# A change to a kernel

A Trainium2 kernel in Tile. Each change is traced through the code before it is run; then its result is given, and at the end why.

## The inputs

From the reference program:

~~~python
kernel_name = 'mk_pixart_seq_d1_seqx_r4_5fe24f'
~~~

The reference program's inputs, by name, type and shape:

~~~text
x: float32 [16, 256, 256]
cond_1024: float32 [16, 256]
ctx_1024: float32 [16, 256, 256]
L0_xcond_W_mod: float32 [256, 1536]
L0_xcond_b_mod: float32 [1536]
L0_xcond_W_qkv: float32 [256, 768]
L0_xcond_b_qkv: float32 [768]
L0_xcond_W_proj: float32 [256, 256]
L0_xcond_b_proj: float32 [256]
L0_xcond_W_qc: float32 [256, 256]
L0_xcond_b_qc: float32 [256]
L0_xcond_W_kvc: float32 [256, 512]
L0_xcond_b_kvc: float32 [512]
L0_xcond_W_cproj: float32 [256, 256]
L0_xcond_b_cproj: float32 [256]
L0_xcond_W_mlp1: float32 [256, 1024]
L0_xcond_b_mlp1: float32 [1024]
L0_xcond_W_mlp2: float32 [1024, 256]
L0_xcond_b_mlp2: float32 [256]
~~~

## The kernel

This version passes the check below. Parts that the changes do not touch are left out, as marked.

~~~python
from collections import defaultdict
from itertools import islice, zip_longest
from contextlib import ExitStack
import concourse.bass as bass
import concourse.tile as tile
from concourse import mybir
from concourse.masks import make_identity
from concourse._compat import with_exitstack
F32 = mybir.dt.float32
F32R = mybir.dt.float32r
AF = mybir.ActivationFunctionType
ALU = mybir.AluOpType
AX = mybir.AxisListType
P = 128
EPS = 1e-6
@with_exitstack
def pixart_block(
    ctx: ExitStack,
    tc: tile.TileContext,
    x, cond, ctxt,
    W_mod, b_mod, W_qkv, W_proj, b_proj, W_qc, W_kvc,
    W_cproj, b_cproj, W_mlp1, W_mlp2, b_mlp2, bias_rows,
    out,
):
    nc = tc.nc
    B, N, H = x.shape
    NH = 16
    HD = H // NH
    SCALE = HD ** -0.5
    NT = N // P
    KC = H // P
    MLP = W_mlp1.shape[1]
    NF = MLP // P
    class InOrder:
        def __init__(self, eng, on):
            self.eng, self.on = eng, on
        def __getattr__(self, op):
            f = getattr(self.eng, op)
            def issue(*a, **k):
                i = f(*a, **k)
                return tc.keep_in_program_order(i) if self.on else i
            return issue
    E_ = {'M': ((-17, -12, -5, -1, 1), (0, 3, 4, 7, 9), (8, 11, 13, 15)), 'LN': {'s': 'pool', 'c': 'pool', 'q': 'pool'}, 'ON': (1, 1, 1), 'H': (7, 11, 14, 15), 'AP': 23, 'DV': (0, 1), 'HP': (1, 0, 2), 'W1P': [(-9, 3), (-8, 3), (-7, 3), (-6, 3), (-4, 5), (-4, 7), (-3, 1), (-3, 5)], 'W2P': [(-4, 7), (-3, 2), (-3, 4), (-3, 6), (-3, 7), (-2, 2), (-2, 4), (-2, 6), (-1, 0), (-1, 1)], 'PRE': 'z0qp z0kp load ld2 ld3 rest one0 silu b12 brow L0a turn L0b b1 L0d scale hik lok T0t z1kp b2 shift T0h T0l ldm hiq loq hiv b1 K0a K0m L1a L1b lov L2a L2b bk z1qa bq K0h K0x K0ya L1e K0l K0s Q0a Q0m Q0h Q0x Q0ya T1t Q0l Q0s T1h V0a V0b T1l bv L2c L3a L3b L3p L3c K1a K1b', 'SL': {(-1, 0): 'Q1a Q1b K1x K1y K1l K1s', (-1, 1): 'T2t T2h T2p V1a Q1x Q1y Q1l Q1s', (-1, 2): 'V1b cpm2', (-1, 3): 'rest z2ka', (-1, 4): 'M0 rest one1 ld4', (-1, 5): 'K2a vone', (-1, 6): 'K2m z2qa', (-1, 7): 'rest c1 one2', (0, 0): 'cpm0 b3 rest', (0, 1): 'rest', (0, 4): 'rest', (1, 0): 'rest', (1, 2): 'rest', (1, 4): 'rest'}}
    PE = InOrder(nc.tensor, True)
    ACT, DVE, POOL, SP = (InOrder(e, True) for e in (nc.scalar, nc.vector, nc.gpsimd, nc.sync))
    const = ctx.enter_context(tc.tile_pool(name="const", bufs=1))
    work = ctx.enter_context(tc.tile_pool(name="work", bufs=2))
    dram = ctx.enter_context(tc.tile_pool(name="dram", bufs=2, space=bass.MemoryType.DRAM))
    psum = ctx.enter_context(tc.tile_pool(name="psum", bufs=2, space=bass.MemoryType.PSUM))
    LONG, SHORT = "gen", "tr"
    ps_turn = [0]
    def ps_gen(name, tag=None):
        if tag is None and ps_turn[0] is not None:
            ps_turn[0] ^= 1
            tag = (SHORT, LONG)[ps_turn[0]]
        tag = tag or SHORT
        return psum.tile([P, 512], F32, tag=tag, name=name, bufs=2)
    wz = const.tile([P, P], F32, name="wz")
    DVE.memset(wz, 0.0)
    ident = const.tile([P, P], F32, name="ident")
    make_identity(nc, ident)
    mhalf = const.tile([P, 2], F32, name="mhalf")
    POOL.memset(mhalf, -0.5)
    big = [const.tile([P, 2, 8, N], F32R, name=f"big{i}") for i in range(3)]
    vts = [const.tile([P, NT, NH, 32], F32, name=f"v{i}") for i in range(3)]
    wself = const.tile([P, 16, H], F32R, name="wself")
    ones = const.tile([8, N], F32, name="ones")
    DVE.memset(ones, 1.0)
    BMOD, BQKV, BQC, BKVC, BM1 = 0, 12, 18, 20, 24
    ct_ = work.tile([B, 2, H], F32, tag="qkh", name="c_sb", bufs=3)
    c_sb, th = ct_[:, 0], ct_[:, 1]
    SP.dma_start(c_sb, cond)
    X = {}
    def tok(ap, b):
        return ap[b].rearrange("(t p) h -> p t h", p=P)
    def load_x(b):
        X[b] = work.tile([P, NT, H], F32, tag="x", name=f"x_{b}", bufs=6)
        SP.dma_start(X[b], tok(x, b))
    brow = const.tile([32, P], F32, name="brow")
    def stage(w_ap, c0, name, tag="pt", bufs=5, t=None, q=SP):
        if t is None:
            t = work.tile([P, KC, H], F32, tag=tag, name=name, bufs=bufs)
        q.dma_start(t, w_ap[:, c0:c0 + H].rearrange("(k p) c -> p k c", p=P))
        return t
    def apart(w):
        return w.rearrange("p k (q c) -> p k c q", c=KC)
    def chunks_of(w):
        return w.rearrange("p k (c q) -> p k c q", c=KC)
    def split(hi, lo, src, eng=POOL, hp=0):
        (DVE, POOL, ACT)[E_['HP'][hp]].tensor_copy(hi, src) if E_['HP'][hp] < 2 else ACT.copy(hi, src)
        eng.tensor_tensor(lo, src, hi, ALU.subtract)
    def stage_rows(t, w_ap):
        for i in range(4):
            r = i % 2 * P + i // 2 * 64
            SP.dma_start(t[32 * i:32 * i + 32], w_ap[r:r + 64].rearrange("(g q) c -> q g c", q=32))
    def wtile(name, c):
        return [const.tile([P, KC, c], F32R, name=f"{name}{s}") for s in ("h", "l")]
# ... lines 98 to 100 left out
    cpT = const.tile([P, 12, B], F32, name="cpT")
    bqkv = const.tile([P, 6, B], F32, name="bqkv")
    sc1 = const.tile([P, 2, 2, B], F32, name="sc1")
    bT = const.tile([P, 32], F32, name="bT")
    bP = const.tile([P, 2, 2, KC], F32, name="bP")
    sT = const.tile([P, KC, B], F32, name="sT")
    cb = const.tile([P, H], F32, name="cb")
    gd = dram.tile([B, 4, H], F32, name="gd", bufs=1)
    cd = dram.tile([1, H], F32, name="cd", bufs=1)
    st = psum.tile([P, 2, 512], F32, tag="st", name="st", bufs=1)
    sp = psum.tile([P, 2, 512], F32, tag="s", name="s", bufs=1)
    spots = []
    def cols(dst, src, rhs, bias, name, stack=False, more=0.0):
        pst = st[:, len(spots) % 2, 2 * B * len(spots):]
        spots.append(name)
        n = 0
        for w in src:
            for t in range(w.shape[2] // P):
                for k in range(KC):
                    PE.matmul(pst[:, n * B:(n + 1) * B], w[:, k, t::2] if stack else w[:, k, t * P:(t + 1) * P], rhs[:, k],
                              start=(k == 0), stop=(k == KC - 1))
                n += 1
        DVE.scalar_tensor_tensor(dst, pst[:, :n * B].rearrange("p (n b) -> p n b", b=B), more,
                                 bias.unsqueeze(2).to_broadcast([P, n, B]), ALU.add, ALU.add)
    def busy(n, where):
        for _ in range(n):
            PE.matmul(where[:, :P], wz, wz, start=True, stop=True)
    ts = [work.tile([P, 2, KC, H], F32, tag="pt", name=f"wf{i}", bufs=5) for i in range(3)]
    wm0, wm1, wk, wq, wv = (ts[i // 2][:, i % 2] for i in range(5))
    dummy = const.tile([P, 2], F32, name="dummy")
    def f_load():
        X[0] = work.tile([P, NT, H], F32, tag="x", name="x_0", bufs=6)
        ACT.dma_start(X[0], tok(x, 0))
        for i, r in enumerate((BQKV, BQC)):
            ACT.dma_start(bP[:, i], bias_rows[r:r + 4].rearrange("(s r) (q c) -> (r q) s c", r=2, c=KC))
        stage(W_mod, H, "", t=wm1)
        SP.dma_start(brow, bias_rows)
        stage(W_qkv, H, "", t=wk)
        stage(W_mod, 0, "", t=wm0)
        stage(W_qkv, 0, "", t=wq)
        load_x(1)
        stage(W_qkv, 2 * H, "", t=wv)
    def f_silu():
        ACT.activation(dummy, mhalf, AF.Tanh)
        ACT.activation(th, c_sb, AF.Tanh, scale=0.5)
        DVE.scalar_tensor_tensor(th, th, 1.0, c_sb, ALU.add, ALU.mult)
    def f_turn():
        pst = st[:, 1, 480:]
        for k in range(KC):
            PE.transpose(pst[:, k * B:(k + 1) * B], th[:, k * P:(k + 1) * P], ident[:B, :B])
        ACT.mul(sT.rearrange("p k b -> p (k b)"), pst[:, :KC * B], 0.5)
    def f_brow():
        pst = sp[:, 1, :32]
        PE.transpose(pst[:, :32], brow, ident[:32, :32])
        ACT.copy(bT, pst[:, :32])
    def f_scale():
        cols(sc1[:, 0], [wm1], sT, bT[:, BMOD + 2:BMOD + 4], "scale", more=1.0)
    def f_shift():
        cols(cpT[:, 0:2], [wm0], sT, bT[:, BMOD:BMOD + 2], "shift")
    def f_b(i):
        w = (wq, wk, wv)[i]
        cols(bqkv[:, 2 * i:2 * i + 2], [w], cpT, bP[:, 0, i] if i < 2 else bT[:, BQKV + 4:BQKV + 6],
             "b" + "qkv"[i], i < 2)
    def f_hi(i):
        src, dst = (wq, wk, wv)[i], (Wq, Wk, Wv)[i][0]
        if i < 2:
            src, dst = apart(src), chunks_of(dst)
        ACT.copy(dst, src)
    def f_lo(i):
        w = (Wq, Wk, Wv)[i]
        if i < 2:
            POOL.tensor_tensor(chunks_of(w[1]), apart((wq, wk)[i]), chunks_of(w[0]), ALU.subtract)
        else:
            POOL.tensor_tensor(w[1], wv, w[0], ALU.subtract)
    def f_mod_load():
        for k, w in ((0, wm0), (2, wm1)):
            stage(W_mod, (3 + k // 2) * H, "", t=w)
    def f_mod(k):
        pst = ps_gen(f"cpm{k}", SHORT)
        for n in range(KC):
            for i in range(KC):
                PE.matmul(pst[:, n * B:(n + 1) * B], (wm0, wm1)[k // 2][:, i, n * P:(n + 1) * P], sT[:, i],
                          start=(i == 0), stop=(i == KC - 1))
        DVE.tensor_tensor(cpT[:, 6 + k:8 + k], pst[:, :KC * B].rearrange("p (n b) -> p n b", b=B),
                          bT[:, BMOD + 6 + k:BMOD + 8 + k].unsqueeze(2).to_broadcast([P, KC, B]), ALU.add)
        if k:
            DVE.tensor_scalar(sc1[:, 1], cpT[:, 8:10], 1.0, None, ALU.add)
    def setup_rest():
        gb = work.tile([B, 2, 2, H], F32, tag="pt", name="gb", bufs=5)
        gA, bb = gb[:, 0], gb[:, 1]
        bc = const.tile([1, H], F32, name="bc")
# ... lines 192 to 216 left out
        cs = work.tile([1, H], F32, tag="xg", name="cs")
# ... lines 218 to 236 left out
    def layernorm(src, name):
        o = Box()
        def stats():
            o.st = work.tile([P, NT, 6], F32, tag="bnst", bufs=4, name=f"st_{name}")
            for t in range(NT):
                DVE.bn_stats(o.st[:, t], src()[:, t])
        def rstd(power=True):
            o.mv = work.tile([P, NT, 2], F32, tag="bnmv", bufs=4, name=f"mv_{name}")
            for t in range(NT):
                DVE.bn_aggr(o.mv[:, t], o.st[:, t])
            o.rs = work.tile([P, NT], F32, tag="rstd", bufs=4, name=f"rs_{name}")
            if power:
                o.pow()
        def pow():
            POOL.tensor_scalar(o.rs, o.mv[:, :, 1], EPS, None, ALU.add)
            POOL.tensor_tensor(o.rs, o.rs, mhalf, ALU.pow)
        def apply(eng=E_['LN'].get(name[0])):
            o.xn = work.tile([P, NT, H], F32, tag="xn", name=f"xn_{name}", bufs=3)
            if eng == "act":
                nb = work.tile([P, NT], F32, tag="rstd", name=f"nb_{name}", bufs=4)
# ... lines 257 to 265 left out
        def apply_half(t):
            if t == 0:
                o.xn = work.tile([P, NT, H], F32, tag="xn", name=f"xn_{name}", bufs=3)
                POOL.tensor_scalar(o.xn[:, t], src()[:, t], o.mv[:, t, 0:1], o.rs[:, t:t + 1],
                                   ALU.subtract, ALU.mult)
            else:
                ACT.activation(o.xn[:, t], src()[:, t], AF.Identity, bias=o.nb[:, t:t + 1],
                               scale=o.rs[:, t:t + 1])
        def apply_bias():
            o.nb = work.tile([P, NT], F32, tag="rstd", name=f"nb_{name}", bufs=4)
            DVE.scalar_tensor_tensor(o.nb, o.mv[:, :, 0], -1.0, o.rs, ALU.mult, ALU.mult)
        o.apply_half, o.apply_bias = apply_half, apply_bias
        def stat(t):
            if t == 0:
                o.st = work.tile([P, NT, 6], F32, tag="bnst", bufs=4, name=f"st_{name}")
            DVE.bn_stats(o.st[:, t], src()[:, t])
        o.steps, o.pow, o.stat = [stats, rstd, apply], pow, stat
        return o
    def transposed(src, name, scale=None, pool=False):
        o = Box()
        def place():
            o.ps = ps_gen(f"psT_{name}", SHORT)
        def turn(fs=range(KC)):
            if len(fs) == KC:
                place()
            for f in fs:
                for t in range(NT):
                    PE.transpose(o.ps[:, f * N + t * P:f * N + (t + 1) * P],
                                 src()[:, t, f * P:(f + 1) * P], ident)
        def high():
            hi = work.tile([P, KC, N], F32R, tag="xTh", name=f"xTh_{name}", bufs=4)
            lo = work.tile([P, KC, N], F32R, tag="xTl", name=f"xTl_{name}", bufs=4)
            o.xT = (hi, lo)
            if scale is None:
                ACT.copy(hi.rearrange("p k n -> p (k n)"), o.ps)
            else:
                for f in range(KC):
                    ACT.activation(hi[:, f], o.ps[:, f * N:(f + 1) * N], AF.Identity, scale=scale[f])
        def low():
            hi, lo = o.xT
            if scale is None:
                DVE.tensor_tensor(lo.rearrange("p k n -> p (k n)"), o.ps,
                                  hi.rearrange("p k n -> p (k n)"), ALU.subtract)
            else:
                for f in range(KC):
                    DVE.scalar_tensor_tensor(lo[:, f], o.ps[:, f * N:(f + 1) * N], scale[f],
                                             hi[:, f], ALU.mult, ALU.subtract)
        def full():
            o.y = work.tile([P, KC, N], F32, tag="y", name=f"y_{name}", bufs=1)
            if scale is None:
                ACT.copy(o.y.rearrange("p k n -> p (k n)"), o.ps)
            else:
                for f in range(KC):
                    ACT.activation(o.y[:, f], o.ps[:, f * N:(f + 1) * N], AF.Identity, scale=scale[f])
        def rest_pool():
            hi, lo = o.xT
            POOL.tensor_tensor(lo, o.y, hi, ALU.subtract)
        def low_pool():
            full()
            rest_pool()
# ... lines 326 to 328 left out
        o.turn, o.high, o.low = turn, high, low_pool if pool else low
        return o
    def mm3(dst, W, f, xT):
        n = 0
        for k in range(KC):
            for a, b in ((W[0], xT[0]), (W[0], xT[1]), (W[1], xT[0])):
                PE.matmul(dst, a[:, k, f * P:(f + 1) * P], b[:, k],
                          start=(n == 0), stop=(n == 3 * KC - 1))
                n += 1
    def mm3_tok(dst, xT, t, W, kn=KC, start=True, stop=True):
        n = 0
        for k in range(kn):
            for a, b in ((xT[0], W[0]), (xT[0], W[1]), (xT[1], W[0])):
                PE.matmul(dst, a[:, k, t * P:(t + 1) * P], b[:, k],
                          start=(start and n == 0), stop=(stop and n == 3 * kn - 1))
                n += 1
    def lane(o, half):
        rows = slice(half * 64, half * 64 + 64)
        for low in (False, True):
# ... lines 348 to 361 left out
    def lanes(x, y):
        if x:
            x.ps, x.fresh = ps_gen(f"ps_{x.name}", LONG), True
        return zip_longest(*(lane(o, half) for half, o in enumerate((x, y)) if o))
    def run(steps, n=12):
        for _ in islice(steps, n):
            pass
    def to_stack(W, src, bias, dst, which, name):
# ... lines 370 to 372 left out
        def first():
            o.ps = ps_gen(f"ps_{name}", LONG)
            mm3(o.ps[:, 0:N], W, 0, src.xT)
        def third():
            mm3(o.ps[:, N:], W, 1, src.xT)
        def second():
            third()
            high()
        def high():
            o.hi = work.tile([P, KC, N], F32R, tag="qkh", name=f"h_{name}", bufs=3)
            for f in range(KC):
                ACT.activation(o.hi[:, f], o.ps[:, f * N:(f + 1) * N], AF.Identity, bias=bias[f])
        def low():
            o.lo = work.tile([P, KC, N], F32R, tag="qkl", name=f"l_{name}", bufs=3)
            for f in range(KC):
                DVE.scalar_tensor_tensor(o.lo[:, f], o.ps[:, f * N:(f + 1) * N], bias[f], o.hi[:, f],
                                         ALU.add, ALU.subtract)
        def low_pool():
            o.lo = work.tile([P, KC, N], F32R, tag="qkl", name=f"l_{name}", bufs=3)
            y = work.tile([P, KC, N], F32, tag="y", name=f"y_{name}", bufs=1)
            for f in range(KC):
                ACT.activation(y[:, f], o.ps[:, f * N:(f + 1) * N], AF.Identity, bias=bias[f])
            POOL.tensor_tensor(o.lo, y, o.hi, ALU.subtract)
        def send(part, q=SP):
            row = (0, 3 - lo_row, lo_row)[part]
            q.dma_start(dst[row:row + 4 * 31 + 1:4].bitcast(F32), (o.hi if part < 2 else o.lo).bitcast(F32))
# ... lines 399 to 402 left out
        o.high, o.low = high, low
        o.send_high = lambda: [send(part) for part in range(2)]
        o.send_low = lambda: send(2)
        o.steps = [first, second]
# ... lines 407 to 410 left out
        def first():
            o.ps = ps_gen(f"psv_{name}", SHORT)
            mm3_tok(o.ps[:, 0:H], src.xT, 0, W)
        def second():
            mm3_tok(o.ps[:, H:], src.xT, 1, W)
            keep()
        def keep():
            ACT.copy(vt[:, :, :, 0:2 * HD:2], o.ps.rearrange("p (t h i) -> p t h i", t=NT, h=NH))
        o.steps = [first, second]
# ... lines 420 to 422 left out
    G = {}
    X2d = dram.tile([B, N, H], F32, name="x2d", bufs=1)
    def load(u):
        if u.kind == "s":
            load_x(u.b)
        else:
            u.ct = work.tile([P, NT, H], F32, tag="c", name=f"c_{u.b}")
            SP.dma_start(u.ct, tok(ctxt, u.b))
    def bc_t(ap):
        return ap.unsqueeze(1).to_broadcast([P, NT, H])
    def build_pre(u):
        b = u.b
        u.mx = None
        if u.kind == "s":
            ln = layernorm(lambda: X[b], f"s{b}")
            u.ln = [ln]
            T = transposed(lambda: ln.xn, f"s{b}", [sc1[:, 0, f, b:b + 1] for f in range(KC)])
            u.T = [T]
            u.K = to_stack(Wk, T, [bqkv[:, 2 + f, b:b + 1] for f in range(KC)], u.k, 1, f"k{b}")
            u.Q = to_stack(Wq, T, [bqkv[:, f, b:b + 1] for f in range(KC)], u.q, 0, f"q{b}")
            u.V = to_v(Wv, T, u.v, f"s{b}")
        else:
            lc = layernorm(lambda: u.ct, f"c{b}")
            lx = layernorm(lambda: X1[b], f"q{b}")
            u.ln = [lc, lx]
            Tc = transposed(lambda: lc.xn, f"c{b}", pool=True)
            Tx = transposed(lambda: lx.xn, f"q{b}", pool=True)
            u.T = [Tc, Tx]
            u.K = to_stack(Wkc, Tc, [bP[:, 1, 1, f:f + 1] for f in range(KC)], u.k, 1, f"kc{b}")
            u.Q = to_stack(Wqc, Tx, [bP[:, 1, 0, f:f + 1] for f in range(KC)], u.q, 0, f"qc{b}")
            u.V = to_v(Wvc, Tc, u.v, f"c{b}")
    def build_post(u):
        b, name = u.b, f"{u.kind}{u.b}"
        W = Wp if u.kind == "s" else Wcp
        o = Box()
        def begin():
            if u.kind == "c":
                return
            G[b] = work.tile([P, 2, H], F32, tag="g", name=f"g_{b}", bufs=3)
            SP.dma_start(G[b].rearrange("p a h -> p (a h)"),
                         gd[b, 0:2].rearrange("a h -> (a h)").partition_broadcast(P))
        def gate():
            if u.kind == "c":
                return
            o.xg = work.tile([P, NT, H], F32, tag="xg", name=f"xg_{b}")
            POOL.tensor_tensor(o.xg, X[b], bc_t(G[b][:, 1]), ALU.add)
        def pull_sums(G):
            if G == 0:
                o.U = work.tile([P, KC, N], F32, tag="U", name=f"U_{name}")
                o.S = work.tile([P, 32], F32, tag="S", name=f"S_{name}")
            SP.dma_start(o.S[64 * G:64 * G + 64], u.oT[1:98:32, G])
        def pull_values(G):
            SP.dma_start(o.U[64 * G:64 * G + 64], u.oT[0:P - 1:2, G])
        def pull(G):
            pull_sums(G)
            pull_values(G)
        o.pull_sums, o.pull_values = pull_sums, pull_values
        def recip():
            DVE.reciprocal(o.S, o.S)
        def spread():
            o.rd = dram.tile([2, 4, 2 * N], F32, tag="rd", name=f"rd_{name}")
            SP.dma_start(o.rd, o.S)
        def back():
            o.R = work.tile([P, KC, N], F32, tag="R", name=f"R_{name}", bufs=1)
            SP.dma_start(o.R, o.rd.rearrange("g h n -> (g h) n").unsqueeze(1).to_broadcast([8, HD, 2 * N]))
        def norm(eng=POOL):
            eng.tensor_tensor(o.U, o.U, o.R, ALU.mult)
        aT = Box()
        def high(eng=POOL):
            aT.xT = [work.tile([P, KC, N], F32R, tag=f"xT{c}", name=f"xT{c}_a{name}", bufs=4) for c in "hl"]
            eng.tensor_copy(aT.xT[0], o.U)
        def low(eng=POOL):
            eng.tensor_tensor(aT.xT[1], o.U, aT.xT[0], ALU.subtract)
        def proj(t, tag=LONG):
            if t == 0:
                o.ps = ps_gen(f"psP_{name}", tag)
            mm3_tok(o.ps[:, t * H:(t + 1) * H], aT.xT, t, W)
        def end():
            t1 = work.tile([P, NT, H], F32, tag="t1", name=f"t1_{name}")
            o.t1 = t1
            ACT.copy(t1.rearrange("p t h -> p (t h)"), o.ps)
        def add():
            t1 = o.t1
            if u.kind == "s":
                POOL.tensor_tensor(t1, t1, bc_t(G[b][:, 0]), ALU.mult)
                X1[b] = work.tile([P, NT, H], F32, tag="x1", name=f"x1_{b}", bufs=6)
                POOL.tensor_tensor(X1[b], o.xg, t1, ALU.add)
            else:
                POOL.tensor_tensor(t1, t1, X1[b], ALU.add)
                o.out = t1
        def store():
            if u.kind == "c":
                SP.dma_start(tok(X2d, b), o.out)
        o.W, o.src, o.tok, o.name = W, aT, True, f"P_{name}"
        o.begin, o.gate, o.proj, o.end, o.add, o.store = begin, gate, proj, end, add, store
        o.pull, o.recip, o.spread, o.back, o.norm, o.high, o.low = pull, recip, spread, back, norm, high, low
        o.added = False
        u.post = o
    def heads(g):
        return [(par, 2 * g + j) for j in range(2) for par in range(2)]
    turn_of_s = [0]
    def s_tile(u, g, par, t, bank=None, home=sp):
# ... lines 525 to 529 left out
        for j in range(2):
            PE.matmul((home[bank] if apart else home[:, bank])[:, j * N:(j + 1) * N],
                      u.q[par * 64:par * 64 + 63, 2 * g + j, t * P:(t + 1) * P],
                      u.k[par * 64:par * 64 + 63, 2 * g + j, :], start=True, stop=True)
            if j == 0:
                yield
        if u.mx is None:
            u.mx = work.tile([P, 2, 2, 4, NT], F32, tag="mx", name=f"mx_{u.n}", bufs=3)
        mx = u.mx.rearrange("p f r a t -> p r f a t")
        a = slice(2 * (g % 2), 2 * (g % 2) + 2)
        if alone or apart:
            src = home[bank] if apart else sp[:, bank]
            DVE.tensor_reduce(mx[:, par, g // 2, a, t], src.rearrange("p (j n) -> p j n", j=2),
                              AX.X, ALU.max)
        elif bank == 1:
            DVE.tensor_reduce(mx[:, :, g // 2, a, t], home.rearrange("p r (j n) -> p r j n", j=2),
                              AX.X, ALU.max)
        yield
    def m_part(u, hf, pst=None):
        m_row(u, hf, m_turn(u, hf, pst))
    def m_turn(u, hf, pst=None):
        if pst is None:
            pst = ps_gen(f"psm_{u.n}_{hf}", SHORT)
        PE.transpose(pst[:16, :P], u.mx[:, hf].rearrange("p r a t -> p (r a t)"), ident)
        return pst
    def m_row(u, hf, pst):
        m = work.tile([16, P], F32R, tag="m", name=f"m_{u.n}_{hf}", bufs=1)
        ACT.mul(m, pst[:16, :P], -1.0)
        SP.dma_start(u.q[63:P:64, 4 * hf:4 * hf + 4, :].bitcast(F32), m.bitcast(F32))
    def t_part(u, pair, par):
        for c in range(NT):
            PE.matmul(st[:, par, c * N:(c + 1) * N],
                      u.k[par * 64:par * 64 + 64, pair, c * P:(c + 1) * P],
                      u.q[par * 64:par * 64 + 64, pair, :], start=True, stop=True)
            if c == 0:
                yield
        yield
    def exp(u, pair):
        u.pt[pair] = work.tile([P, 2, NT, N], F32, tag="pt", name=f"pt_{u.n}_{pair}", bufs=5)
        ACT.activation(u.pt[pair].rearrange("p r c n -> p (r c n)"), st.rearrange("p r n -> p (r n)"),
                       AF.Exp, scale=SCALE)
    later = []
    def exps():
        for f in later:
            f()
        later.clear()
    def in_turn(*pieces):
        for _ in range(2):
            for f in pieces:
                next(f)
    def av_part(u, g):
        if g % 2 == 0:
            u.po = ps_gen(f"o_{u.n}_{g}", SHORT).rearrange("p (g n) -> p g n", g=2)
        for c in range(NT):
            for h in range(4):
                par, pair = h // 2, 2 * g + h % 2
                PE.matmul(u.po[h * 32:(h + 1) * 32, g % 2], u.v[:, c, par * 8 + pair], u.pt[pair][:, par, c],
                          start=(c == 0), stop=(c == NT - 1), tile_position=(0, h * 32))
        if g == 3:
            o_out(u, 1)
    def o_out(u, half):
        if True:
            if half == 0:
                u.oT = work.tile([P, 2, 2, N], F32, tag="oT", name=f"oT_{u.n}", bufs=1)
            ACT.copy(u.oT[:, half].rearrange("p g n -> p (g n)"), u.po.rearrange("p g n -> p (g n)"))
    AHEAD = 5
    seq = [("s", b) for b in range(AHEAD)]
# ... lines 597 to 599 left out
        seq.append(("c", b))
    units = []
    for n, (kind, b) in enumerate(seq):
        u = Box()
        u.n, u.kind, u.b = n, kind, b
        u.qk, u.v = big[n % 3], vts[n % 3]
        u.q, u.k = u.qk[:, 0], u.qk[:, 1]
        u.pt = {}
        u.ready = False
        units.append(u)
    nu = len(units)
    M = {}
    def mlp_load(b):
        m = M[b] = Box()
        m.h, m.hT = {}, {}
        m.xt = work.tile([P, NT, H], F32, tag="x", name=f"x2_{b}", bufs=6)
        SP.dma_start(m.xt, tok(X2d, b))
        m.ln = layernorm(lambda: m.xt, f"m{b}")
    def mlp_bias(b):
        POOL.tensor_tensor(M[b].xt, M[b].xt, bc_t(cb), ALU.add)
    def mlp_stats(b):
        M[b].ln.steps[0]()
        M[b].ln.steps[1]()
    def mlp_apply(b):
        M[b].ln.steps[2]("dve")
    def mlp_residual(b):
        m = M[b]
        m.g = work.tile([P, 2, H], F32, tag="g", name=f"gm_{b}", bufs=3)
        SP.dma_start(m.g.rearrange("p a h -> p (a h)"),
                     gd[b, 2:4].rearrange("a h -> (a h)").partition_broadcast(P))
        m.xg = work.tile([P, NT, H], F32, tag="xg", name=f"xmg_{b}")
        DVE.tensor_tensor(m.xg, m.xt, bc_t(m.g[:, 1]), ALU.add)
    def mlp_T(b):
        m = M[b]
        pst = ps_gen(f"psT_m{b}", SHORT)
        for f in range(KC):
            for t in range(NT):
                PE.transpose(pst[:, f * N + t * P:f * N + (t + 1) * P],
                             m.ln.xn[:, t, f * P:(f + 1) * P], ident)
        y = work.tile([P, KC, N], F32, tag="y", name=f"xTf_m{b}", bufs=1)
        hi, lo = (Wkc, Wqc)[b % 2]
        for f in range(KC):
            DVE.tensor_scalar(y[:, f], pst[:, f * N:(f + 1) * N], sc1[:, 1, f, b:b + 1],
                              cpT[:, 6 + f, b:b + 1], ALU.mult, ALU.add)
        if b in E_['DV']:
            DVE.tensor_copy(hi, y)
        else:
            for f in range(KC):
                ACT.activation(hi[:, f], pst[:, f * N:(f + 1) * N], AF.Identity,
                               bias=cpT[:, 6 + f, b:b + 1], scale=sc1[:, 1, f, b:b + 1])
        DVE.tensor_tensor(lo, y, hi, ALU.subtract)
        m.xT = (hi, lo)
    NCH = NF // 2
    def mlp_first(b, c, park=None):
        ph = ps_gen(f"ph_{b}_{c}", LONG).rearrange("p (j n) -> p j n", j=2)
        for j in range(2):
            mm3(ph[:, j], W1, 2 * c + j, M[b].xT)
        if park is not None:
            kept = work.tile([P, 2, N], F32, tag=park[0], name=f"hk_{b}_{c}", bufs=park[1])
            for j in range(2):
                f = BM1 + 2 * c + j
                DVE.tensor_scalar(kept[:, j], ph[:, j], bT[:, f:f + 1], None, ALU.add)
            ph = kept
        M[b].h[c] = ph
    def mlp_gelu(b, c):
        ph = M[b].h.pop(c)
        hf = work.tile([P, 2, N], F32, tag="pt", name=f"hf_{b}_{c}", bufs=5)
        hh = work.tile([P, 2, N], F32R, tag="qkh", name=f"hh_{b}_{c}", bufs=3)
        hl = work.tile([P, 2, N], F32R, tag="qkl", name=f"hl_{b}_{c}", bufs=3)
        for dst in (hf, hh):
            if b == 0:
                ACT.activation(dst, ph, AF.Gelu_apprx_tanh)
                continue
            for j in range(2):
                f = BM1 + 2 * c + j
                ACT.activation(dst[:, j], ph[:, j], AF.Gelu_apprx_tanh, bias=bT[:, f:f + 1])
        POOL.tensor_tensor(hl, hf, hh, ALU.subtract)
        M[b].hT[c] = (hh, hl)
    def mlp_second(b, c):
        m = M[b]
        hT = m.hT.pop(c)
        if c == 0:
            m.po = [(sp, st)[b % 2][:, t, :H] for t in range(NT)]
        for t in range(NT):
            mm3_tok(m.po[t], hT, t, [W2[0][:, 2 * c:2 * c + 2], W2[1][:, 2 * c:2 * c + 2]],
                    kn=2, start=(c == 0), stop=(c == NCH - 1))
        if c == NCH - 1:
            t1 = work.tile([P, NT, H], F32, tag="t1", name=f"mt_{b}")
            for t in range(NT):
                DVE.tensor_tensor(t1[:, t], m.po[t], m.g[:, 0], ALU.mult)
            y = work.tile([P, NT, H], F32, tag="x1", name=f"y_{b}", bufs=6)
            DVE.tensor_tensor(y, m.xg, t1, ALU.add)
            SP.dma_start(tok(out, b), y)
    W1P, W2P = E_['W1P'], E_['W2P']
    W1 = [wself[:, 8 * i:8 * i + 8].rearrange("p (k c) h -> p k (c h)", k=KC) for i in range(2)]
    W2 = [big[2][:, 0], big[2][:, 1]]
    def mlp_w1():
        wf = []
        SP.dma_start(cb, cd[0].partition_broadcast(P))
        for j in range(4):
            wf.append(stage(W_mlp1, j * H, f"w1_{j}", "x", 6))
            yield
        for j in range(4):
            c = slice(j * H, (j + 1) * H)
            split(W1[0][:, :, c], W1[1][:, :, c], wf[j], hp=1)
            yield
    def mlp_w2():
        wf = []
        for j in range(4):
            wf.append(work.tile([P, 2, H], F32, tag="x", name=f"w2_{j}", bufs=6))
            SP.dma_start(wf[j], W_mlp2[j * H:(j + 1) * H].rearrange("(k p) c -> p k c", p=P))
            yield
        wgm = stage(W_mod, 5 * H, "wgm", "g", 3)
        gB, bb = [work.tile([B, 2, H], F32, tag="c", name=n) for n in ("gB", "bb2")]
        SP.dma_start(bb[:, 0], b_mod[5 * H:6 * H].partition_broadcast(B))
        SP.dma_start(bb[:, 1], b_mlp2.partition_broadcast(B))
        for j, t in enumerate(wf):
            yield
            split(W2[0][:, 2 * j:2 * j + 2], W2[1][:, 2 * j:2 * j + 2], t, hp=2)
        yield
        pst = ps_gen("ps_gm")
        for k in range(KC):
            PE.matmul(pst[:B, :H], sT[:, k], wgm[:, k], start=(k == 0), stop=(k == KC - 1))
        DVE.tensor_tensor(gB[:, 0], pst[:B, :H], bb[:, 0], ALU.add)
        DVE.tensor_tensor(gB[:, 1], bb[:, 1], gB[:, 0], ALU.mult)
        SP.dma_start(gd[:, 2:4], gB)
    for u in units:
        build_pre(u)
        build_post(u)
    at = defaultdict(list)
    w1, w2, rest = mlp_w1(), mlp_w2(), setup_rest()
    u0, u1 = units[:2]
    def one_rows(i):
        for par in range(2):
            SP.dma_start(big[i][par * 64 + 63:par * 64 + 64, 1].bitcast(F32), ones)
    u2 = units[2]
    word = {}
    for n, v in (("0", u0), ("1", u1), ("2", u2)):
        for c in "KQV":
            o = getattr(v, c)
            for k, f in zip("abc", o.steps):
                word[c + n + k] = f
        for k, f in zip("abc", v.ln[0].steps):
            word["L" + n + k] = f
        word["L" + n + "d"] = lambda v=v: v.ln[0].steps[2]("dve")
        word["L" + n + "e"] = lambda v=v: v.ln[0].steps[2]("act")
        word["T" + n + "a"] = lambda v=v: (v.T[0].turn(), v.T[0].high())
        word["T" + n + "b"] = v.T[0].low
    for n, v in (("0", u0), ("1", u1), ("2", u2)):
        word["T" + n + "t"], word["T" + n + "h"], word["T" + n + "l"] = v.T[0].parts
        word["T" + n + "p"] = v.T[0].low_pool
        for c in "KQ":
# ... lines 752 to 754 left out
            word[c + n + "p"] = o.low_pool
            for q, k in enumerate("xys"):
                word[c + n + k] = lambda o=o, q=q: o.send(q)
                word[c + n + k + "a"] = lambda o=o, q=q: o.send(q, ACT)
# ... lines 759 to 765 left out
    for n in range(3):
        for h, c in enumerate("qk"):
            for e, q in (("", DVE), ("p", POOL)):
                word[f"z{n}{c}{e}"] = lambda n=n, h=h, q=q: q.memset(big[n][:, h].bitcast(F32), 0.0)
            word[f"z{n}{c}a"] = lambda n=n, h=h: ACT.copy(
                big[n][:, h].rearrange("p a (b c) -> p (a b) c", c=P),
                wz.unsqueeze(1).to_broadcast([P, 16, P]))
    for n in range(40):
        word[f"b{n}"] = lambda n=n: busy(n, sp[:, 0])
        word[f"d{n}"] = lambda n=n: busy(n, ps_gen("ps_warm", SHORT))
        word[f"c{n}"] = lambda n=n: busy(n, st[:, 1])
    for n in (2, 3, 4):
        word[f"ld{n}"] = lambda n=n: load(units[n])
    u3 = units[3]
    for k, f in zip("abpc", (u3.ln[0].steps[0], lambda: u3.ln[0].steps[1](False), u3.ln[0].pow, u3.ln[0].steps[2])):
        word["L3" + k] = f
    word["ldm"], word["cpm0"], word["cpm2"] = f_mod_load, lambda: f_mod(0), lambda: f_mod(2)
    word["M0"] = lambda: m_part(u0, 0)
    word["rest"] = lambda: next(rest, None)
    word["vone"] = lambda: [POOL.memset(v[:, :, :, 1:2 * HD:2], 1.0) for v in vts]
    for n, f in (("load", f_load), ("silu", f_silu), ("turn", f_turn), ("brow", f_brow),
                 ("scale", f_scale), ("shift", f_shift)):
        word[n] = f
    for i in range(3):
        for n, f in (("b", f_b), ("hi", f_hi), ("lo", f_lo)):
            word[n + "qkv"[i]] = lambda f=f, i=i: f(i)
    for w in E_['PRE'].split():
        word[w]()
    for p, ws in E_['SL'].items():
        at[p] += [word[w] for w in ws.split()]
    ACT.on, POOL.on, SP.on = E_['ON']
    at_end = defaultdict(list)
    def end(p, f, *a):
        at_end[p // 16 - 1, p % 16].append(lambda: f(*a))
    for b, ps in enumerate(E_['M']):
        for p, f in zip(ps, (mlp_load, mlp_bias, mlp_stats, mlp_apply, mlp_T)):
            end(p, f, b)
    for c, p in enumerate(E_['H']):
        end(p, mlp_first, 0, c, (("c", 2), ("x1", 6))[c // 2])
    def unit(n):
        return units[n] if 0 <= n < nu else None
    def visit(n, k, home=sp):
        v, e = unit(n + 1), k
        s = []
        if v:
            s = [s_tile(v, e // 2, par, e % 2, par, home) for par in range(2)]
        if n < 0:
            in_turn(*s)
            return
        t = [t_part(units[n], k, par) for par in range(2)]
        in_turn(*s)
        in_turn(*t)
        later.append(lambda: exp(units[n], k))
    def spare(n, gate=True):
        p1, _, p3 = (v and v.post for v in map(unit, (n - 1, n - 2, n - 3)))
        if p3 and not p3.added:
            p3.add()
        if p1 and gate:
            p1.gate()
    def beat(n, k):
        if n < 0:
            visit(n, k, (st, sp)[k % 2])
            return
        cur, prev, nxt = unit(n), unit(n - 1), unit(n + 1)
        q2, q3, q4 = (v if v and v.n >= m else None
# ... lines 831 to 845 left out
        if k == 6:
            if q2 and not n:
                q2.V.keep()
            if p2 and not alone:
                p2.end()
        visit(n, k)
        if k == 0:
# ... lines 853 to 855 left out
            if q3 and q3.ready:
                q3.T[0].place()
                pst = m_turn(cur, 1, q3.T[0].ps[:, N:])
                q3.T[0].turn((0,))
            else:
                pst = m_turn(cur, 1)
            m_row(cur, 1, pst)
            if q2:
                q2.K.low()
            if prev:
                p1.pull_sums(1)
            if q2:
                q2.K.send_low()
            if p2:
                p2.norm()
                p2.high()
                p2.low()
        elif k == 1:
            exps()
# ... lines 875 to 877 left out
            if lc:
                lc.ln[0].steps[0]()
            if lx:
                if lx.b in (0, B - 1):
                    lx.ln[1].steps[0]()
                lx.ln[1].steps[1]()
                if lx.b == B - 1:
                    lx.ln[1].apply_half(0)
                else:
                    lx.ln[1].steps[2]()
        elif k == 2:
            exps()
            if cur:
                av_part(cur, 0)
            if q3:
                q3.T[0].turn((1,) if q3.ready else (0, 1))
            if ls:
                ls.ln[0].steps[0]()
            elif prev:
                p1.recip()
# ... lines 898 to 900 left out
        elif k == 3:
# ... lines 902 to 918 left out
            if lx and lx.b == B - 1:
                lx.ln[1].apply_bias()
        elif k == 4:
            if nxt and lx:
                m_part(nxt, 0)
            if lx and lx.b == B - 1:
                lx.ln[1].apply_half(1)
            exps()
            if alone:
                p2.end()
            if cur:
                av_part(cur, 1)
            if nxt and not lx:
                m_part(nxt, 0)
            if lx:
                lx.T[1].turn()
            if q2:
                q2.Q.low()
                q2.Q.send_low()
            if q3 and q3.kind == "c":
                q3.T[0].rest_pool()
                spare(n, not lc)
            if ls:
                ls.ln[0].steps[1]()
                ls.ln[0].steps[2]()
                ls.ready = True
        elif k == 5:
            exps()
# ... lines 947 to 949 left out
            if lc:
                lc.ln[0].steps[1]()
                lc.ln[0].steps[2]()
                lc.ready = True
            v = unit(n + 5)
            if v and v.kind == "c":
                load(v)
            if prev:
                p1.back()
# ... lines 959 to 976 left out
        elif k == 7:
            exps()
            run(q3.vk if q3 and p2 else lanes(q3 and q3.V, q3 and q3.K))
            if late:
                p2.add()
                p2.added = True
            elif lc:
                lc.ln[1].steps[0]()
            v = unit(n + 5)
            if v and v.kind == "s":
                load(v)
            if n == nu - 1:
                p2.add()
                p2.store()
    ps_turn[0] = None
    for n in range(-1, nu):
        ACT.on = E_['ON'][0] or n >= nu - 1
        for k in range(8):
            beat(n, k)
            for f in at[n, k]:
                f()
            if (n - nu, k) in W1P:
                next(w1, None)
            if (n - nu, k) in W2P:
                next(w2, None)
            for q in (2 * k, 2 * k + 1):
                for f in at_end[n - nu, q]:
                    f()
    last = units[-1]
    ACT.activation(dummy, mhalf, AF.Gelu_apprx_tanh)
    av_part(last, 3)
    o, o1 = last.post, units[-2].post
    pst = iter([lambda: o.pull(1), lambda: [f(DVE) for f in (o1.norm, o1.high, o1.low)],
                lambda: (o.recip(), o.spread()), lambda: o1.proj(0, SHORT), lambda: o1.proj(1),
                lambda: (o1.end(), o1.add(), o1.store(), o.back()), lambda: None,
                o.norm, o.high, o.low, lambda: None,
                lambda: o.proj(0, SHORT), lambda: o.proj(1), lambda: (o.end(), o.add(), o.store())])
    chunks = [(b, c) for b in range(B) for c in range(NCH)]
    mlp_first(*chunks[4])
    mlp_gelu(*chunks[0])
    next(pst)()
    mlp_first(*chunks[5])
    next(pst)()
    for i, (b, c) in enumerate(chunks):
        ACT.on = i < E_['AP']
        if i + 1 < len(chunks):
            mlp_gelu(*chunks[i + 1])
        if c == 0 and 0 < b < B - 1:
            mlp_T(b + 1)
        if i > 3 and i + 2 < len(chunks):
            mlp_first(*chunks[i + 2])
        if i > 0:
            mlp_second(*chunks[i - 1])
        for _, f in zip(range(1), pst):
            f()
        if c == 0 and 2 < b + 2 < B:
            mlp_bias(b + 2)
            mlp_stats(b + 2)
            mlp_apply(b + 2)
        if c == 2:
            mlp_residual(b)
        if c == 2 and b + 3 < B:
            mlp_load(b + 3)
    mlp_second(*chunks[-1])
_P = 'L0_xcond_'
_INS = ['x', 'cond_1024', 'ctx_1024'] + [_P + n for n in (
    'W_mod', 'b_mod', 'W_qkv', 'W_proj', 'b_proj', 'W_qc', 'W_kvc',
    'W_cproj', 'b_cproj', 'W_mlp1', 'W_mlp2', 'b_mlp2')] + ['bias_rows']
_OUTS = [((16, 256, 256), 'float32')]
def _layout(inputs):
    import numpy as _np
    def heads_inner(a):
        s = a.shape
        return a.reshape(s[:-1] + (s[-1] // 128, 8, 16)).swapaxes(-1, -2).reshape(s)
    a = {n: _np.asarray(v) for n, v in inputs.items()}
    for n, c in (("qkv", 512), ("qc", 256), ("kvc", 256)):
# ... lines 1053 to 1055 left out
    a["bias_rows"] = _np.concatenate(
        [a[_P + n].reshape(-1, 128) for n in ("b_mod", "b_qkv", "b_qc", "b_kvc", "b_mlp1")])
    return {n: _np.ascontiguousarray(v) for n, v in ((n, a[n]) for n in _INS)}
def kernel(**inputs):
    import numpy as _np
# ... lines 1061 to 1063 left out
    from concourse.bass_utils import run_bass_kernel_spmd as _run
    nc = _bacc.Bacc("TRN2", target_bir_lowering=False, num_devices=1)
    arrays, args = {}, []
    for name, a in _layout(inputs).items():
        arrays[f"in_{name}_dram"] = a
        args.append(nc.dram_tensor(f"in_{name}_dram", a.shape, _mybir.dt.from_np(a.dtype), kind="ExternalInput").ap())
    for i, (shape, dtype) in enumerate(_OUTS):
        dt = _mybir.dt.from_np(_np.dtype(dtype))
        args.append(nc.dram_tensor(f"out_{i}_dram", shape, dt, kind="ExternalOutput").ap())
    with _tile.TileContext(nc, schedule_with_timeline_sim=True) as tc:
        pixart_block(tc, *args)
    r = _run(nc, [arrays], core_ids=[0])
    return r.results[0]["out_0_dram"]
~~~

## The check

Each version is built for the chip and then run in the instruction-level simulator with its race detector on. The run must end, and the outputs must be finite and agree with the reference within bounds. A version can fail by a data race, a semaphore race, a deadlock, NaN or inf, wrong values, a read of memory that it has not written, or a refusal by the build. The simulator fills memory that was never written with NaN and refuses most reads of bytes that still belong to an earlier tile. Tile gives a tile its slot at its first write; tiles of one tag take their slots in the order in which the code first writes them, while other ready work may be reordered; a deadlock over slots is found when the kernel is built.

## Change 1, to the kernel above

~~~diff
--- before.py
+++ after.py
@@ -40,7 +40,7 @@
                 i = f(*a, **k)
                 return tc.keep_in_program_order(i) if self.on else i
             return issue
-    E_ = {'M': ((-17, -12, -5, -1, 1), (0, 3, 4, 7, 9), (8, 11, 13, 15)), 'LN': {'s': 'pool', 'c': 'pool', 'q': 'pool'}, 'ON': (1, 1, 1), 'H': (7, 11, 14, 15), 'AP': 23, 'DV': (0, 1), 'HP': (1, 0, 2), 'W1P': [(-9, 3), (-8, 3), (-7, 3), (-6, 3), (-4, 5), (-4, 7), (-3, 1), (-3, 5)], 'W2P': [(-4, 7), (-3, 2), (-3, 4), (-3, 6), (-3, 7), (-2, 2), (-2, 4), (-2, 6), (-1, 0), (-1, 1)], 'PRE': 'z0qp z0kp load ld2 ld3 rest one0 silu b12 brow L0a turn L0b b1 L0d scale hik lok T0t z1kp b2 shift T0h T0l ldm hiq loq hiv b1 K0a K0m L1a L1b lov L2a L2b bk z1qa bq K0h K0x K0ya L1e K0l K0s Q0a Q0m Q0h Q0x Q0ya T1t Q0l Q0s T1h V0a V0b T1l bv L2c L3a L3b L3p L3c K1a K1b', 'SL': {(-1, 0): 'Q1a Q1b K1x K1y K1l K1s', (-1, 1): 'T2t T2h T2p V1a Q1x Q1y Q1l Q1s', (-1, 2): 'V1b cpm2', (-1, 3): 'rest z2ka', (-1, 4): 'M0 rest one1 ld4', (-1, 5): 'K2a vone', (-1, 6): 'K2m z2qa', (-1, 7): 'rest c1 one2', (0, 0): 'cpm0 b3 rest', (0, 1): 'rest', (0, 4): 'rest', (1, 0): 'rest', (1, 2): 'rest', (1, 4): 'rest'}}
+    E_ = {'M': ((-46, -37, -26, -24, -20), (-26, -17, -10, -8, 1), (-3, 1, 4, 7, 9), (8, 11, 13, 15)), 'LN': {'s': 'pool', 'c': 'pool', 'q': 'pool'}, 'ON': (1, 1, 1), 'H': (7, 11, 14, 15), 'AP': 23, 'DV': (1, 2), 'E': (-14, -6, -2, 2), 'HP': (1, 0, 2), 'W1P': [(-9, 3), (-8, 3), (-7, 3), (-6, 3), (-4, 5), (-4, 7), (-3, 1), (-3, 5)], 'W2P': [(-4, 3), (-4, 7), (-3, 2), (-3, 4), (-3, 6), (-3, 7), (-2, 2), (-2, 4), (-2, 6), (-1, 0)], 'PRE': 'z0qp z0kp load ld2 ld3 rest one0 silu b12 brow L0a turn L0b b1 L0d scale hik lok T0t z1kp b2 shift T0h T0l ldm hiq loq hiv b1 K0a K0m L1a L1b lov L2a L2b bk z1qa bq K0h K0x K0ya L1e K0l K0s Q0a Q0m Q0h Q0x Q0ya T1t Q0l Q0s T1h V0a V0b T1l bv L2c L3a L3b L3p L3c K1a K1b', 'SL': {(-1, 0): 'Q1a Q1b K1x K1y K1l K1s', (-1, 1): 'T2t T2h T2p V1a Q1x Q1y Q1l Q1s', (-1, 2): 'V1b cpm2', (-1, 3): 'rest z2ka', (-1, 4): 'M0 rest one1 ld4', (-1, 5): 'K2a vone', (-1, 6): 'K2m z2qa', (-1, 7): 'rest c1 one2', (0, 0): 'cpm0 b3 rest', (0, 1): 'rest', (0, 4): 'rest', (1, 0): 'rest', (1, 2): 'rest', (1, 4): 'rest'}}
     PE = InOrder(nc.tensor, True)
     ACT, DVE, POOL, SP = (InOrder(e, True) for e in (nc.scalar, nc.vector, nc.gpsimd, nc.sync))
     const = ctx.enter_context(tc.tile_pool(name="const", bufs=1))
@@ -609,6 +609,7 @@
         units.append(u)
     nu = len(units)
     M = {}
+    order = [0] + list(range(2, B)) + [1]
     def mlp_load(b):
         m = M[b] = Box()
         m.h, m.hT = {}, {}
@@ -621,7 +622,7 @@
         M[b].ln.steps[0]()
         M[b].ln.steps[1]()
     def mlp_apply(b):
-        M[b].ln.steps[2]("dve")
+        M[b].ln.steps[2]("pool" if b < 2 else "dve")
     def mlp_residual(b):
         m = M[b]
         m.g = work.tile([P, 2, H], F32, tag="g", name=f"gm_{b}", bufs=3)
@@ -647,7 +648,7 @@
             for f in range(KC):
                 ACT.activation(hi[:, f], pst[:, f * N:(f + 1) * N], AF.Identity,
                                bias=cpT[:, 6 + f, b:b + 1], scale=sc1[:, 1, f, b:b + 1])
-        DVE.tensor_tensor(lo, y, hi, ALU.subtract)
+        (DVE if b else POOL).tensor_tensor(lo, y, hi, ALU.subtract)
         m.xT = (hi, lo)
     NCH = NF // 2
     def mlp_first(b, c, park=None):
@@ -661,13 +662,43 @@
                 DVE.tensor_scalar(kept[:, j], ph[:, j], bT[:, f:f + 1], None, ALU.add)
             ph = kept
         M[b].h[c] = ph
+    def mlp_lanes(b, c, tag):
+        ph = [ps_gen(f"ph_{b}_{c}_{j}", LONG) for j in range(2)]
+        fresh = [True, True]
+        for half in range(2):
+            for low in (False, True):
+                for k in range(KC):
+                    for a, w in (((1, 0),) if low else ((0, 0), (0, 1))):
+                        for j in range(2):
+                            rows = slice((half ^ j) * 64, (half ^ j) * 64 + 64)
+                            PE.matmul(ph[j][:, :N], W1[w][rows, k, (2 * c + j) * P:(2 * c + j + 1) * P],
+                                      M[b].xT[a][rows, k], start=fresh[j],
+                                      stop=(half == 1 and low and k == KC - 1), skip_group_check=True)
+                            fresh[j] = False
+        kept = work.tile([P, 2, N], F32, tag=tag, name=f"hk_{b}_{c}", bufs=4)
+        f = BM1 + 2 * c
+        ACT.activation(kept[:, 0], ph[0][:, :N], AF.Identity, bias=bT[:, f:f + 1])
+        DVE.tensor_scalar(kept[:, 1], ph[1][:, :N], bT[:, f + 1:f + 2], None, ALU.add)
+        M[b].h[c] = kept
+    def mlp_ahead(b, c):
+        ph = M[b].h.pop(c)
+        hf = work.tile([P, 2, N], F32, tag="pt", name=f"hf_{b}_{c}", bufs=5)
+        hh, hl = (big[0][:, i, 2 * c:2 * c + 2] for i in range(2))
+        ACT.activation(hf, ph, AF.Gelu_apprx_tanh)
+        yield
+        ACT.activation(hh, ph, AF.Gelu_apprx_tanh)
+        POOL.tensor_tensor(hl, hf, hh, ALU.subtract)
+        M[b].hT[c] = (hh, hl)
+        yield
     def mlp_gelu(b, c):
+        if c in M[b].hT:
+            return
         ph = M[b].h.pop(c)
         hf = work.tile([P, 2, N], F32, tag="pt", name=f"hf_{b}_{c}", bufs=5)
         hh = work.tile([P, 2, N], F32R, tag="qkh", name=f"hh_{b}_{c}", bufs=3)
         hl = work.tile([P, 2, N], F32R, tag="qkl", name=f"hl_{b}_{c}", bufs=3)
         for dst in (hf, hh):
-            if b == 0:
+            if b < 2:
                 ACT.activation(dst, ph, AF.Gelu_apprx_tanh)
                 continue
             for j in range(2):
@@ -679,7 +710,7 @@
         m = M[b]
         hT = m.hT.pop(c)
         if c == 0:
-            m.po = [(sp, st)[b % 2][:, t, :H] for t in range(NT)]
+            m.po = [(sp, st)[order.index(b) % 2][:, t, :H] for t in range(NT)]
         for t in range(NT):
             mm3_tok(m.po[t], hT, t, [W2[0][:, 2 * c:2 * c + 2], W2[1][:, 2 * c:2 * c + 2]],
                     kn=2, start=(c == 0), stop=(c == NCH - 1))
@@ -704,25 +735,25 @@
             split(W1[0][:, :, c], W1[1][:, :, c], wf[j], hp=1)
             yield
     def mlp_w2():
+        wgm = stage(W_mod, 5 * H, "wgm", "g", 3)
+        gB, bb = [work.tile([B, 2, H], F32, tag="c", name=n) for n in ("gB", "bb2")]
+        SP.dma_start(bb[:, 0], b_mod[5 * H:6 * H].partition_broadcast(B))
+        SP.dma_start(bb[:, 1], b_mlp2.partition_broadcast(B))
+        yield
         wf = []
         for j in range(4):
             wf.append(work.tile([P, 2, H], F32, tag="x", name=f"w2_{j}", bufs=6))
             SP.dma_start(wf[j], W_mlp2[j * H:(j + 1) * H].rearrange("(k p) c -> p k c", p=P))
             yield
-        wgm = stage(W_mod, 5 * H, "wgm", "g", 3)
-        gB, bb = [work.tile([B, 2, H], F32, tag="c", name=n) for n in ("gB", "bb2")]
-        SP.dma_start(bb[:, 0], b_mod[5 * H:6 * H].partition_broadcast(B))
-        SP.dma_start(bb[:, 1], b_mlp2.partition_broadcast(B))
-        for j, t in enumerate(wf):
-            yield
-            split(W2[0][:, 2 * j:2 * j + 2], W2[1][:, 2 * j:2 * j + 2], t, hp=2)
-        yield
         pst = ps_gen("ps_gm")
         for k in range(KC):
             PE.matmul(pst[:B, :H], sT[:, k], wgm[:, k], start=(k == 0), stop=(k == KC - 1))
         DVE.tensor_tensor(gB[:, 0], pst[:B, :H], bb[:, 0], ALU.add)
-        DVE.tensor_tensor(gB[:, 1], bb[:, 1], gB[:, 0], ALU.mult)
+        POOL.tensor_tensor(gB[:, 1], bb[:, 1], gB[:, 0], ALU.mult)
         SP.dma_start(gd[:, 2:4], gB)
+        for j, t in enumerate(wf):
+            yield
+            split(W2[0][:, 2 * j:2 * j + 2], W2[1][:, 2 * j:2 * j + 2], t, hp=2)
     for u in units:
         build_pre(u)
         build_post(u)
@@ -800,8 +831,10 @@
     for b, ps in enumerate(E_['M']):
         for p, f in zip(ps, (mlp_load, mlp_bias, mlp_stats, mlp_apply, mlp_T)):
             end(p, f, b)
+    for c, p in enumerate(E_['E']):
+        end(p, mlp_lanes, 0, c, ("xTh", "xTl")[c % 2])
     for c, p in enumerate(E_['H']):
-        end(p, mlp_first, 0, c, (("c", 2), ("x1", 6))[c // 2])
+        end(p, mlp_first, 1, c, (("c", 2), ("x1", 6))[c // 2])
     def unit(n):
         return units[n] if 0 <= n < nu else None
     def visit(n, k, home=sp):
@@ -1011,7 +1044,9 @@
                 lambda: (o1.end(), o1.add(), o1.store(), o.back()), lambda: None,
                 o.norm, o.high, o.low, lambda: None,
                 lambda: o.proj(0, SHORT), lambda: o.proj(1), lambda: (o.end(), o.add(), o.store())])
-    chunks = [(b, c) for b in range(B) for c in range(NCH)]
+    chunks = [(b, c) for b in order for c in range(NCH)]
+    own = len(chunks) - NCH
+    ahead = (f for c in range(NCH) for f in mlp_ahead(1, c))
     mlp_first(*chunks[4])
     mlp_gelu(*chunks[0])
     next(pst)()
@@ -1021,22 +1056,24 @@
         ACT.on = i < E_['AP']
         if i + 1 < len(chunks):
             mlp_gelu(*chunks[i + 1])
-        if c == 0 and 0 < b < B - 1:
+        if c == 0 and 1 < b < B - 1:
             mlp_T(b + 1)
-        if i > 3 and i + 2 < len(chunks):
+        if i > 3 and i + 2 < own:
             mlp_first(*chunks[i + 2])
         if i > 0:
             mlp_second(*chunks[i - 1])
         for _, f in zip(range(1), pst):
             f()
-        if c == 0 and 2 < b + 2 < B:
+        if 7 < i < E_['AP'] and i % 2 == 0:
+            next(ahead)
+        if c == 0 and 1 < b < B - 2:
             mlp_bias(b + 2)
             mlp_stats(b + 2)
             mlp_apply(b + 2)
         if c == 2:
             mlp_residual(b)
-        if c == 2 and b + 3 < B:
-            mlp_load(b + 3)
+        if c == 2 and b != 1 and (b or 1) + 3 < B:
+            mlp_load((b or 1) + 3)
     mlp_second(*chunks[-1])
 _P = 'L0_xcond_'
 _INS = ['x', 'cond_1024', 'ctx_1024'] + [_P + n for n in (
~~~

### Trace

**1. The hunks.** Sizes: B=16, N=H=256, NT=KC=2, NCH=4 (four W1 column blocks of 256).
- `E_`: 'M' gets four rows (batches 0 to 3), 'DV' becomes (1, 2), 'E' is new, and W2P gains (-4,3) and loses (-1,1).
- `order` = 0, 2..15, 1.
- `mlp_apply`: passes "pool" for b<2.
- `mlp_T`: `lo` is computed on POOL for b=0.
- `mlp_lanes`: two LONG PSUM tiles, 64-row matmuls, `kept` in tags xTh/xTl (bufs 4).
- `mlp_ahead`: writes `big[0][:, i, 2c:2c+2]` and takes `hf` in tag pt.
- `mlp_gelu`: early return; no bias for b<2.
- `mlp_second`: sp/st chosen by position in `order`.
- `mlp_w2`: wgm (tag g) and gB, bb (tag c) come first; the splits into `big[2]` come last.
- Schedule: `mlp_lanes` for batch 0; the parked `mlp_first` moves to batch 1 (tags c, x1).
- Tail loop: new conditions for T, first, ahead, bias and load.

**2. Positions.** `end(p)` files under `(p//16-1, p%16)`, fired at n-nu, k=q//2.
- Batch 0: load -46 at (-4,k1), bias -37 at (-4,k5), stats -26 at (-3,k3), apply -24 at (-3,k4), T -20 at (-3,k6).
- Lanes: -14 at (-2,k1), -6 at (-2,k5), -2 at (-2,k7), 2 at (-1,k1).
- Batch 1: load (-3,k3), bias -17 at (-3,k7), stats -10 at (-2,k3), apply (-2,k4), T (-1,k0).
- Batch 2: load -3 at (-2,k6), T 9 at (-1,k4). Batch 3: load to apply, (-1,k4) to (-1,k7).

**3. Is W1 complete before the first lanes?** `w1` has four stage steps and four split steps. The last split is at (-3,5), before (-2,k1). `cb` is loaded at (-9,3), before any `mlp_bias`. Both are in place.

**4. Does `mlp_T` overwrite weights still needed?** It writes `(Wkc, Wqc)[b % 2]`.
- T(0) overwrites Wkc at (-3,k6); the old code did so at (-1,k0).
- Wkc is read by the K projection of each cross unit. Printed: `run(... lanes(q3 and q3.V, q3 and q3.K))` at k==7, and `q2.K.low()` at k==0.
- If q3 is unit n+3, the last unit's K runs at n=nu-4, k7, and its low part at (-3,k0), both before (-3,k6).
- The definition of q2/q3/q4 and the k==6 block are left out, so the exact last read cannot be fixed.
- T(1) overwrites Wqc at (-1,k0), earlier than the old (-1,k4). `q2.Q.low()` at k==4 of n=nu-3 follows the last Q product under the same reading.
- T(2) overwrites Wkc at (-1,k4). Batch 0's last reader is lanes c=3 at (-1,k1), so that write comes after it.
- T(3), at tail i=4 (b=2, c=0), overwrites Wqc. Batch 1's readers are `mlp_first(1,c)` at p=7, 11, 14, 15, all inside the loop.
- T(b+1) at c==0 of b overwrites batch b-1's buffer. For i=8 (b=3), T(4) writes Wkc; batch 2's firsts were chunks 4, 5 (before the loop) and 6, 7 (i=4, 5). First(3,2) at i=8 reads Wqc. First(4,0) comes at i=10. No reader is cut off.

**5. `mlp_lanes` accumulation.**
- For j=0, half 0 uses rows 0:64; for j=1, rows 64:128; half 1 swaps them.
- Products: (a,w) = (0,0), (0,1), (1,0), which are the three terms of `mm3`, over both k and both row halves. The sum is complete.
- `start=fresh[j]` is true only on the first matmul into each bank; `stop` falls on the last.
- lhsT and rhs share `rows`, starting at partition 0 or 64.

**6. Do two row tiles write one bank together?** The Trainium skill, "PSUM — Partial Sum Buffer", states that different row tiles may not access one bank at once and that software must synchronise them.
- Within a half, the two row tiles go to different banks, ph[0] and ph[1].
- The last two matmuls of half 0 are ph[0] from rows 0:64, then ph[1] from rows 64:128.
- The first matmul of half 1 is j=0 with `rows` = (1^0)*64, so rows 64:128 into ph[0]. It follows its own row tile's previous matmul and cannot stream before that one has streamed.
- The next is j=1, rows 0:64 into ph[1]. It is issued two places after rows 64:128 wrote ph[1], and directly after rows 64:128 wrote ph[0].
- So ph[0] is written by row tile 0 and, two instructions later, by row tile 64. The same holds for ph[1] with the tiles exchanged.
- The Trainium skill, "TensorE: Matmul & The Clock Gate", states that matmuls in different row groups start a few ns apart and overlap. Start and end order is kept, but overlap is allowed.
- The half-0 pair runs almost side by side, and each half-1 matmul waits only for its own tile. The swap therefore begins just as the other tile's write to that bank drains.
- No semaphore lies between them: all are on PE, and no other engine touches ph until the end. Queue order is the only ordering.
- `lanes` in the passing code allocates one tile for `x`; how `lane` separates the halves is left out, so it cannot close this.
- The two writes, row tile 0 then row tile 64, into one accumulating bank with nothing but queue order between them, remain unordered on the printed lines.

**7. Slots.**
- `kept` holds two xTh and two xTl slots of four until `mlp_gelu(0,c)` in the tail. Others share these tags: `transposed.high` and `aT.xT`, each freed by matmuls a few beats later, with two slots left. o1's aT and o's aT follow in the tail after gelu(0,0). Tight, but no cycle is shown.
- Tag c (2 slots): bb, then gB at step 6 of w2, (-3,7); both are free after the `gd` DMA. Parked kept (1,0) and (1,1) then hold both until i=8 to 14. No later c tile is printed.
- Tag x1 (6): two parked, X1 of the last units, and the y outputs fit.
- Tag g (3): wgm lives from (-4,3) to (-3,7), when only cross units run and G is skipped.
- Tag x (6): xt0 and xt1 long-lived, w1_2, w1_3 freed at (-3,1) and (-3,5), w2_0..3 arriving (-4,7) to (-3,6). At (-3,6): xt0, xt1, w2_0..3 = 6. w2_0 is split at (-2,2), w2_1 at (-2,4), so load(2) at (-2,6) and load(3) fit. In the tail xt1 is held to the end with three or four others.

**8. `w2` step count.** Steps: 1 preamble, 4 loads, step 6 runs the gm block to the first yield, steps 7 to 9 split j=0..2, step 10 splits j=3. W2P has 10 entries. The splits into `big[2]` at (-2,2) onward are one place earlier than the old (-2,4)… corrected: in the old code step 5 reached the first yield at (-3,7) and split 0 ran at (-2,2) as well. The timing is unchanged.

**9. `ahead`.** i = 8, 10, ..., 22 gives 8 calls, two per chunk, so all four hT are set. `big[0]` is free of attention by then. `mlp_gelu(1,c)` returns early. `kept` already has its bias, matching `b < 2`.

**10. Coverage.** Loads: 0 to 3 scheduled, 4 at b=0, b+3 for b=2..12 gives 5..15. Bias, stats and apply cover 4..15 (b=2..13). T covers 3..15. First covers up to chunk 59. sp/st alternate by position; batch 15 takes sp and batch 1 takes st.

**11. Weighing.** The bookkeeping closes throughout. The open item is the row-tile swap of step 6, first met at (-2,k1); it resembles an existing `lane` pattern whose lines are left out, and each swapped matmul waits behind its own tile. Lesser risks are a slot deadlock in xTh/xTl and the early Wkc overwrite. The riskiest access, the half-1 matmul into ph[0], is held behind the preceding matmul on rows 64:128, which ends after the earlier write to ph[0]. A pass is the narrow forecast.

Verdict before the run: it passes the check (chance of passing: 57 in 100).

### Result

The version failed with a data race.

~~~text
PsumBankConflict: PSUM bank conflict (core 0): PE WRITE(ph_0_0_0_9912) and the earlier PE WRITE(ph_0_0_0_9912) both use PSUM bank 6, partitions 0-31, and nothing orders them: the earlier instruction is PE instruction #6148 and engine PE is only synchronized with PE instructions through #6120. PSUM collision: two Tensor Engine matmuls from different row tiles (stationary operands at SBUF partitions 0 and 64, tiling mode 64x128) write the same PSUM bank quadrant (partitions 0-127 and 0-127) without ordering. The PE array runs different row tiles of one tiling mode concurrently; on trn2 this is NRT error 1004 (PSUM_COLLISION) at 4 or more fp32 columns per matmul and silently wrong sums at 1-2 columns.
Prior Instruction I-9924 :  PE Matmult out=[dt.float32@ph_0_0_0_9912_set:[[512, 128], [1, 256]]] in=[dt.float32r@wkcl_90_set+256:[[512, 64], [1, 256]], dt.float32r@wself_81_set+1024:[[4096, 64], [1, 128]]] start_tensor_calc=False stop_tensor_calc=False tile_size=(64, 128) tile_position=(0, 0) 
Current Instruction I-9926 :  PE Matmult out=[dt.float32@ph_0_0_0_9912_set:[[512, 128], [1, 256]]] in=[dt.float32r@wkch_89_set+32768:[[512, 64], [1, 256]], dt.float32r@wself_81_set+262144:[[4096, 64], [1, 128]]] start_tensor_calc=False stop_tensor_calc=False tile_size=(64, 128) tile_position=(64, 0) 
~~~

## Trying a fix

Step 6 found it: ph_0_0_0 is written by I-9924 at tile_position (0, 0), then by I-9926 at (64, 0), after the `half ^ j` swap. Each row tile needs its own bank, and the two partial sums must be added after evacuation.

~~~diff
--- before.py
+++ after.py
@@ -664,20 +664,22 @@
         M[b].h[c] = ph
     def mlp_lanes(b, c, tag):
-        ph = [ps_gen(f"ph_{b}_{c}_{j}", LONG) for j in range(2)]
-        fresh = [True, True]
-        for half in range(2):
+        ph = [ps_gen(f"ph_{b}_{c}_{r}", LONG) for r in range(2)]
+        for j in range(2):
+            fresh = [True, True]
             for low in (False, True):
                 for k in range(KC):
                     for a, w in (((1, 0),) if low else ((0, 0), (0, 1))):
-                        for j in range(2):
-                            rows = slice((half ^ j) * 64, (half ^ j) * 64 + 64)
-                            PE.matmul(ph[j][:, :N], W1[w][rows, k, (2 * c + j) * P:(2 * c + j + 1) * P],
-                                      M[b].xT[a][rows, k], start=fresh[j],
-                                      stop=(half == 1 and low and k == KC - 1), skip_group_check=True)
-                            fresh[j] = False
+                        for r in range(2):
+                            rows = slice(r * 64, r * 64 + 64)
+                            PE.matmul(ph[r][:, j * N:(j + 1) * N], W1[w][rows, k, (2 * c + j) * P:(2 * c + j + 1) * P],
+                                      M[b].xT[a][rows, k], start=fresh[r],
+                                      stop=(low and k == KC - 1), skip_group_check=True)
+                            fresh[r] = False
         kept = work.tile([P, 2, N], F32, tag=tag, name=f"hk_{b}_{c}", bufs=4)
-        f = BM1 + 2 * c
-        ACT.activation(kept[:, 0], ph[0][:, :N], AF.Identity, bias=bT[:, f:f + 1])
-        DVE.tensor_scalar(kept[:, 1], ph[1][:, :N], bT[:, f + 1:f + 2], None, ALU.add)
+        for j in range(2):
+            f = BM1 + 2 * c + j
+            ACT.activation(kept[:, j], ph[0][:, j * N:(j + 1) * N], AF.Identity, bias=bT[:, f:f + 1])
+        flat = kept.rearrange("p j n -> p (j n)")
+        DVE.tensor_tensor(flat, ph[1], flat, ALU.add)
         M[b].h[c] = kept
     def mlp_ahead(b, c):
~~~

Each bank now sees one row tile only. Output j=0 ends before the start for j=1 clears that bank's bits, so no open group is lost. Each bank's 512 columns fill one bank, and the count stays at two LONG tiles. The DVE sum reads one PSUM operand and adds each bias once. Remaining risks are faults that the race hid: slots of xTh and xTl, or the early overwrite of Wkc. They lower the chance, but no printed line shows either. Chance of passing: 77 in 100.

The patched version passed the check.

The pass confirms that one bank per row tile, with the two partial sums added afterwards, removes the conflict; the patched version was not run on a chip. "Each row tile needs its own bank" is stricter than the rule: a wait between the two row tiles' writes to one bank would also order them. The sums need not both be evacuated before they are added either: only `ph[0]` is copied out first, and the DVE sum reads `ph[1]` from PSUM. It cures the fault and keeps the 64-row pairs in `mlp_lanes`. It gives up the separate evacuation of each output: the DVE sum waits for both ACT copies. Each bias enters once, through `ACT.activation`; the DVE sum only carries it along in `flat`.

## Why change 1 failed

The deciding rule is on the PSUM page that step 6 cites: different row tiles must not access one bank at once, and software must synchronise them. That page gives error 1004 at 4 or more fp32 columns. These matmuls write 256 columns, so a chip is exposed too whenever the two overlap (not run).

Before the change, `mlp_first` served batch 0, and its `mm3` takes `a[:, k, f * P:(f + 1) * P]` over all 128 partitions, so these lines had no row tiles.

The trace in hindsight. Step 6 found the pair and ended with the writes "unordered on the printed lines". Step 11 then overrode it: the matmul "is held behind the preceding matmul on rows 64:128, which ends after the earlier write to ph[0]". That assumed a matmul waits until its predecessor on the same row tile has finished. Step 6's "cannot stream before that one has streamed" claimed less: it orders the streaming and leaves the earlier write free to be still draining. The Trainium skill, "TensorE: Matmul & The Clock Gate", gives start and end order, and says one matmul's drain overlaps the next one's fill. That does not make I-9926 start after I-9924 ends. Step 11 also leaned on resemblance to `lane`, which step 6 had set aside. `(half ^ j)` with a fixed `ph[j]` and no other engine in between was enough to forecast the bank conflict. The slot worry in xTh/xTl and the early Wkc overwrite both stand in the patched version and did not fail there.

To carry over. When a change splits matmuls into row tiles, list for each PSUM tile which start partitions write it. If two row tiles of one tiling mode write the same quadrant of one bank with only PE queue order between them, forecast a bank conflict, even when another matmul lies between the two.
